# A change to a kernel

A Trainium2 kernel in raw Bass. Each change is traced through the code before it is run; then its result is given, and at the end why.

## The inputs

From the reference program:

~~~python
kernel_name = 'mk_audio_tower_d1_tok_audfeat256_r4_a49ae5'
~~~

The reference program's inputs, by name, type and shape:

~~~text
x: float32 [32, 4, 250]
L0_tok_W1: float32 [64, 4]
L0_tok_b1: float32 [64]
L0_tok_W2: float32 [64, 64]
L0_tok_b2: float32 [64]
L0_tok_W3: float32 [64, 4]
L0_tok_b3: float32 [64]
L0_tok_W4: float32 [64, 64]
L0_tok_b4: float32 [64]
L0_attn_e: float32 [4, 512, 64]
L0_attn_p: float32 [512, 64]
L0_attn_ln_scale: float32 [64]
L0_attn_W_q: float32 [8, 64, 64]
L0_attn_W_k: float32 [8, 64, 64]
L0_attn_W_v: float32 [8, 64, 64]
L0_attn_W_o: float32 [64, 512]
L0_attn_gamma: float32 [1, 8, 1, 1]
L0_ffn_gate_w: float32 [64, 16]
L0_ffn_gate_b: float32 [16]
L0_ffn_w1: float32 [16, 64, 128]
L0_ffn_b1: float32 [16, 128]
L0_ffn_w2: float32 [16, 128, 64]
L0_ffn_b2: float32 [16, 64]
L0_ffn_gamma: float32 [64]
L0_ffn_beta: float32 [64]
~~~

## The kernel

This version passes the check below. Parts that the changes do not touch are left out, as marked.

~~~python
from contextlib import ExitStack
import numpy as np
import concourse.bass as bass
from concourse import mybir
ALU = mybir.AluOpType
ACT = mybir.ActivationFunctionType
AX = mybir.AxisListType
F32 = mybir.dt.float32
F32R = mybir.dt.float32r
BF16 = mybir.dt.bfloat16
ds = bass.ds
B, D_IN, L = 32, 4, 250
D = 64
H = 8
E = 16
F = 128
G = 16
R = 128 // E
STEPS = 8
T = L // 2
PAIRS = B // 2
C = 2 * L
CH = 4
NCHUNK = PAIRS * CH
LANES = 4
ROUNDS = 2
LP = PAIRS // (ROUNDS * LANES)
EPS = 1e-5
BIG = 3.0e38
PARTS = 3
XROWS = PARTS * PARTS * D_IN
AROWS = XROWS + PARTS
HALF = 64
XK = HALF + AROWS
ONES2 = 1.0019378662109375
Q_ROW, ONE_ROW, K_ROW, S_ROWS = 64, 80, 96, 112
C_IDENT = 0
C_W1, C_W2, C_MS1, C_MS2 = 128, 129, 130, 131
C_IND = 132
C_II = C_IND + H
C_COLS = C_II + D
def constants():
    c = np.zeros((128, C_COLS), np.float32)
    c[:, C_IDENT:C_IDENT + 128] = np.eye(128)
    for half in (0, HALF):
        for part in range(1, PARTS):
            rows = slice(half + part, half + XROWS, PARTS)
            for r in (rows, half + XROWS + part):
                c[r, C_W1] = -1.0
                c[r, C_W2] = -1.0 if part == 2 else 0.0
    c[64:, C_MS1] = -1.0
    c[Q_ROW + H:Q_ROW + 2 * H, C_MS2] = -1.0
    c[K_ROW + H:K_ROW + 2 * H, C_MS2] = -1.0
    c[:, C_II:C_II + D] = np.tile(np.eye(D), (2, 1))
# ... lines 55 to 58 left out
def build(nc, cst, xin, xparts, aw1, aw2, cw1, cw2, w24, wqT, wkT, wvT, woT, wq, wk, gam, lns,
          gw, gb, w1, b1, w2, b2, fg, fb, out):
    with ExitStack() as ctx:
        def sb(name, shape, dt=F32):
            return ctx.enter_context(nc.sbuf_tensor(name, shape, dt))
        def sem(name):
            return ctx.enter_context(nc.semaphore(name))
        def f32(ap):
            return ap.bitcast(F32)
        bank = [ctx.enter_context(nc.psum_tensor(f"bank{i}", [128, 512], F32)) for i in range(8)]
# ... lines 69 to 107 left out
        def phase(*tensors):
            with ExitStack() as scope:
                return [[scope.enter_context(nc.sbuf_tensor(f"{name}{j}", shape, dt)) for j in range(n)]
                        for name, n, shape, dt in tensors]
        st_a, st_b, sh0, sh1, miu, (xa,), (xw,), (x_in,), (x_res,), (x_part,), (wqv_sb,), (wko_sb,), (wraw,), (b1m,), (b2p,), \
            (awt,), (awr,) = phase(
            ("st_a", LANES, [128, 2, L + 1], F32), ("st_b", LANES, [128, 2, L + 1], F32),
            ("sh0_", LANES, [128, 2, L], F32), ("sh1_", LANES, [128, 2, L], F32), ("miu", LANES, [128, C], F32),
            ("xa", 1, [128, PAIRS * C], BF16), ("xw", 1, [128, PAIRS // 2 * C], BF16),
            ("x_in", 1, [128, 2, L], F32), ("x_res", 1, [128, 2, L], F32), ("x_part", 1, [128, 2, PARTS, L], BF16),
            ("wqv_sb", 1, [128, H, 128], F32), ("wko_sb", 1, [128, H, 64], F32),
            ("wraw", 1, [128, 4, H * D], F32), ("b1m", 1, [128, G], F32), ("b2p", 1, [128, G, D], F32),
            ("awt", 1, [XK, 3, 2, D], F32), ("awr", 1, [XK, 2, 2, D], BF16))
        m1, s2, u_sb, sq, sq2, prob, y_att = phase(
            ("m1_", 2, [128, H, C], F32R), ("s2_", 2, [S_ROWS, C], F32R), ("u", 2, [T, CH, H * D], F32), ("sq", 2, [T, H, D], F32),
            ("sq2_", 2, [T, H, D // 2], F32),
            ("prob", PROBS, [T, 2, 2, L], F32), ("y_att", 2, [128, L], F32))
        relu_sb, gated, (y_moe,), (y_low,), (y_high,), (yt,), (yh,), (stats2,), (yz,), (res,), wb = phase(
            ("relu", 3, [128, C], F32), ("gated", 8, [128, C], F32), ("y_moe", 1, [128, C], F32), ("y_low", 1, [128, C], F32),
# ... lines 127 to 139 left out
        b_ln, b_inv, b_hc, b_z, b_xn, b_sum = (sem(n) for n in ("b_ln", "b_inv", "b_hc", "b_z", "b_xn", "b_sum"))
        b_xt, b_rnd, b_s1 = sem("b_xt"), sem("b_rnd"), sem("b_s1")
        b_pj, b_ev, b_red, b_gl = (sem(n) for n in ("b_pj", "b_ev", "b_red", "b_gl"))
        b_dup = [sem(f"b_dup{u}") for u in range(4)]
        b_qkw, b_qt, b_rnd2, b_s2, b_row = (sem(n) for n in ("b_qkw", "b_qt", "b_rnd2", "b_s2", "b_row"))
        b_sc, b_exp, b_cap, b_pv = sem("b_sc"), sem("b_exp"), sem("b_cap"), sem("b_pv")
        b_y, b_f, b_half, b_res = sem("b_y"), sem("b_f"), sem("b_half"), sem("b_res")
        c_ln, c_hn, c_xt, c_s1, c_lg, c_gate, c_e, c_wt, c_wbs = (
            sem(n) for n in ("c_ln", "c_hn", "c_xt", "c_s1", "c_lg", "c_gate", "c_e", "c_wt", "c_wbs"))
# ... lines 149 to 151 left out
        def full(t):
            return t[tuple(slice(None) for _ in t.shape)]
        def gate_count(p, n):
            first = min(n, 13) + max(0, n - 16)
            return n if p == 0 else GATE + (p - 1) * (GATE - 3) + first
        def wait(eng, s, value):
            if not (isinstance(value, int) and value <= 0):
                eng.wait_ge(s, value)
        W_LOADS = [(wqv_sb[0:64, :, :], wqT), (wko_sb[0:64, :, :], wkT),
                   (wqv_sb[64:128, :, :], wvT), (wko_sb[64:128, :, :], woT)]
        A_LOADS = [(c_sb, cst), (aw1_sb, aw1), (aw2_sb, aw2), (cw1_sb, cw1), (cw2_sb, cw2),
                   (w24_sb, w24), (gam_sb, gam)]
        B_LOADS = [(wraw[:, 0, :], wq), (wraw[:, 1, :], wk), (lns_sb, lns), (gw_sb, gw), (gb_sb, gb),
                   (w1_sb, w1), (b1_sb, b1), (w2_sb, w2), (b2raw, b2), (fg_sb, fg), (fb_sb, fb)]
        def steps(step):
            for p in range(PAIRS + 2):
                step(p, p % 2, 0 <= p - 2, 0 <= p - 1 < PAIRS, p < PAIRS, p + 1 < PAIRS)
        def first_step(p):
            return p == 0
        def lane_out(j):
            return bank[2 * j + 1][0:T, :].rearrange("p (c a d) -> p a c d", c=CH, a=2)
        def tokens_a(j, i):
            return h_all[:, 2 * LANES * CH * i:2 * LANES * CH * (i + 1), :]\
                .rearrange("p (a k c) d -> p a k c d", a=2, k=LANES)[:, :, j, :, :]
        def is_g(k):
            return k >= 8 and k % 2 == 0
        def units(v):
            return range(0) if v == 0 else range(3 * (v - 1), 3 * v) if v < 3 else range(2 * v, 2 * v + 2)
        def valid(q):
            return 0 <= q < PAIRS
        def wait_read(eng, q, g):
            n_act = sum(k <= g for k in ACT_GROUPS)
            if g in ACT_GROUPS:
                wait(eng, c_relu, len(ACT_GROUPS) * q + n_act)
            else:
                wait(eng, c_gated, (G - len(ACT_GROUPS)) * q + g + 1 - n_act)
        def wait_gated(eng, q, g):
            if g in ACT_GROUPS:
                wait(eng, c_gatep, len(ACT_GROUPS) * q + sum(k <= g for k in ACT_GROUPS))
            else:
                wait_read(eng, q, g)
        def up_bank(g):
            return bank[4 + g % 4]
        block = ctx.enter_context(nc.Block())
        @block.sync
        def _(sp):
# ... lines 198 to 202 left out
            def replicate(dst, half, rev, p0, n, s, d0):
                cols = slice(p0 * C, (p0 + n) * C)
                src = xparts[rev, :, :].rearrange("p (d c) -> (p d) c", d=D_IN)[:, cols]
                sp.dma_start(dst[half:half + XROWS, d0 * C:(d0 + n) * C],
                             src.unsqueeze(1).to_broadcast([PARTS * D_IN, PARTS, n * C])).then_inc(s, 16)
# ... lines 208 to 215 left out
            def duplicate(p, j, u):
                sp.wait_ge(b_ev, 16 * p + 9 + 2 * u)
                for a in range(2):
                    sp.dma_start(f32(m1[j][64 - 64 * a:128 - 64 * a, 2 * u + a, :]),
                                 f32(m1[j][64 * a:64 * a + 64, 2 * u + a, :])).then_inc(b_dup[u], 16)
            def step_b(p, j, old2, old, new, ln):
                if new:
                    duplicate(p, j, 0)
                    duplicate(p, j, 1)
                    sp.wait_ge(b_s2, p + 1)
                    wait(sp, b_sc, 16 * (p - 1))
                    for k in range(2):
                        sp.dma_start(f32(m2[j][ONE_ROW + k:ONE_ROW + k + 1, :, :]),
                                     f32(s2[j][Q_ROW + k * H:Q_ROW + (k + 1) * H, :])).then_inc(b_row, 16)
                    duplicate(p, j, 2)
                    duplicate(p, j, 3)
            steps(step_b)
            for i in range(PAIRS):
                sp.wait_ge(c_pout, i + 1)
                sp.dma_start(out[ds(i * 2, 2), :, :].rearrange("b (k t) d -> t (b k) d", k=2), res[:, :, :])\
                    .then_inc(c_out, 16)
            sp.wait_ge(c_out, 16 * PAIRS)
        @block.gpsimd
        def _(gp):
            count = [0]
            def done(ins):
                count[0] += 1
                ins.then_inc(s_prepg, 1)
                gp.wait_ge(s_prepg, count[0])
# ... lines 245 to 290 left out
            def wide(t):
                return t.unsqueeze(2).to_broadcast([T, CH, D])
            def centred(p, s_out):
                gp.tensor_tensor(hc[:, :, :], h_all[:, ds(p * CH, CH), :], wide(aggr[:, :, 0]), ALU.subtract)\
                    .then_inc(s_out, 1)
            def b_scales(p):
# ... lines 297 to 318 left out
                gp.tensor_tensor(xn[:, :, :, :], z[:, :, :].unsqueeze(2).to_broadcast([T, CH, 2, D]),
                                 lns4, ALU.mult).then_inc(b_xn, 1)
            def step_b(p, j, old2, old, new, ln):
                if first_step(p):
                    b_scales(0)
                if new:
                    for k in range(8):
                        q = k % 2
                        gp.wait_ge(b_ev, 16 * p + k + 1)
                        wait(gp, b_red, 8 * p + k - 1)
                        gp.tensor_tensor(sq2[q][:, :, :], sq[q][:, :, 0:D // 2], sq[q][:, :, D // 2:D], ALU.add)\
                            .then_inc(b_sum, 1)
                    gp.wait_ge(b_red, 8 * p + 8)
                    wait(gp, b_qt, p)
                    gp.tensor_tensor(
                        qkw[:, :, Q_ROW:Q_ROW + 2 * H].rearrange("p c (a h) -> p c a h", a=2),
                        qk[:, :, 0, :].unsqueeze(2).to_broadcast([T, CH, 2, H]), gneg4, ALU.mult).then_inc(b_qkw, 1)
                    gp.tensor_tensor(
                        qkw[:, :, K_ROW:K_ROW + 2 * H].rearrange("p c (a h) -> p c a h", a=2),
                        qk[:, :, 1, :].unsqueeze(2).to_broadcast([T, CH, 2, H]), gneg4, ALU.mult).then_inc(b_qkw, 1)
                if ln:
                    b_scales(p + 1)
            steps(step_b)
            def c_scales(q):
                if valid(q):
                    gp.wait_ge(c_ln, 2 * q + 2)
                if valid(q - 4):
                    gp.wait_ge(c_fin, 2 * (q - 4) + 2)
                wait(gp, c_hn, min(q, PAIRS))
                wait(gp, c_yz, q - 4)
                gp.tensor_scalar(cneg[:, :, :], cagg[:, :, :, 0], -1.0, None, ALU.mult)
# ... lines 350 to 354 left out
            def gate_group(q, g):
                n = len(ACT_GROUPS) * q + ACT_GROUPS.index(g)
                gp.wait_ge(c_relu, n + 1)
                gp.wait_ge(c_wbs, q + 1)
                wait(gp, c_dn, 8 * q + g // 2 - 3)
                gp.tensor_tensor(gated[g % 8][:, :], relu_sb[n % 3][:, :], wb[q % 2][:, :], ALU.mult).then_inc(c_gatep, 1)
            def c_total(q):
                gp.wait_ge(c_yl, q + 1)
                gp.wait_ge(c_yh, q + 1)
                wait(gp, c_f, q)
                gp.tensor_tensor(y_moe[:, :], y_low[:, :], y_high[:, :], ALU.add).then_inc(c_y, 1)
# ... lines 366 to 378 left out
            def step_c(p):
                c_scales(p + 1)
                for n, g in enumerate(ACT_GROUPS):
                    if valid(p - 1):
                        gate_group(p - 1, g)
                    if n == 2 and valid(p - 2):
                        c_total(p - 2)
                    if n in (3, 4) and valid(p - 3):
                        c_result(p - 3, n - 3)
            for p in range(-1, PAIRS + 3):
                step_c(p)
        @block.scalar
        def _(act):
# ... lines 392 to 395 left out
            act.wait_ge(a_xin, 16)
            for dst, src in W_LOADS:
                act.dma_start(full(dst), full(src)).then_inc(ld_w, 16)
            def evac(j, i, k):
                act.wait_ge(a_mm[j], i * STEPS + k + 1)
                ps = bank[2 * j][:, 0:C].rearrange("p (b l) -> p b l", b=2)
                if k < STEPS - 1:
                    act.activation(st_a[j][:, :, 1:L + 1], ps, ACT.Relu).then_inc(a_sa[j], 1)
                else:
                    wait(act, a_c[j], i)
                    act.activation(sh0[j][0:64, :, 1:L], ps[0:64, :, 0:L - 1], ACT.Relu)
                    act.activation(sh1[j][64:128, :, 0:L - 1], ps[64:128, :, L - 2::-1], ACT.Relu)\
                        .then_inc(a_sa[j], 1)
            def body_a(i):
                for k in range(STEPS):
                    for j in range(LANES):
                        evac(j, i, k)
                for j in range(0, LANES, 2):
                    act.wait_ge(a_c[j], i + 1)
                    wait(act, a_t[j], i)
                    act.activation(miu[j][:, :], bank[2 * j][:, 0:C], ACT.Relu).then_inc(a_miu[j], 1)
                for j in range(1, LANES, 2):
                    act.wait_ge(a_t[j], i + 1)
                    act.activation(tokens_a(j, i), lane_out(j), ACT.Copy).then_inc(a_h[j], 1)
            def round_b(p, j):
                act.wait_ge(b_xt, p + 1)
                wait(act, b_s1, p)
                act.activation(rnd1[:, :], bank[0][:, 0:C], ACT.Copy).then_inc(b_rnd, 1)
                if first_step(p):
                    act.wait_ge(s_prepg, PREP_G)
                wait(act, b_sc, 16 * (p - 1))
                act.activation(s2[j][0:64, :], bank[0][0:64, 0:C], ACT.Copy).then_inc(b_rnd, 1)
            act.wait_ge(s_prepg, PREP_GA)
            for i in range(ROUNDS):
                body_a(i)
            round_b(0, 0)
            def evac_y(p, b):
                act.wait_ge(b_pv, 8 * p + 4 * b + 4)
                wait(act, b_f, p)
                act.activation(y_att[b][:, :], bank[1][:, 0:L], ACT.Copy).then_inc(b_y, 1)
            def step_b(p, j, old2, old, new, ln):
                def exps(v, c):
                    n = 2 * v + c
                    n += 16 * (p - 1)
                    act.wait_ge(b_sc, n + 1)
                    wait(act, b_pv, 8 * (p - 1) + v - 3)
                    act.activation(prob[v % PROBS][:, :, c, :], bank[5 + n % 3][0:T, 0:C].rearrange("p (h l) -> p h l", h=2),
                                   ACT.Exp).then_inc(b_exp, 1)
                def unit(k):
                    src = bank[2 + k % 3]
                    act.wait_ge(b_pj, 16 * p + k + 1)
                    if is_g(k):
                        wait(act, b_sc, 16 * (p - 1))
                        for a in range(2):
                            last = act.activation(m1[j][64 * a:64 * a + 64, k - 8 + a, :],
                                                  src[64 * a:64 * a + 64, 0:C], ACT.Copy)
                        last.then_inc(b_ev, 1)
                    elif k < 8:
                        wait(act, b_sum, 8 * p + k - 1)
                        act.activation(sq[k % 2][:, :, :], src[0:T, :].rearrange("p (h d) -> p h d", h=H), ACT.Square)\
                            .then_inc(b_ev, 1)
                    else:
                        wait(act, b_pv, 8 * (p - 1))
                        act.activation(u_sb[j][:, (k - 8) // 2, :], src[0:T, :], ACT.Copy).then_inc(b_ev, 1)
                for v in range(8):
                    if new and v == 0 and not first_step(p):
                        round_b(p, j)
                    rest = list(units(v)) if new else []
                    for c in range(2):
                        if old:
                            exps(v, c)
                        if rest:
                            unit(rest.pop(0))
                    if v == 0 and old2:
                        evac_y(p - 2, 1)
                    if v == 4 and old:
                        evac_y(p - 1, 0)
                    for k in rest:
                        unit(k)
                    if new and v == 5:
                        act.wait_ge(b_qt, p + 1)
                        wait(act, b_s2, p)
                        act.activation(rnd2[64:S_ROWS, :], bank[0][64:S_ROWS, 0:C], ACT.Copy).then_inc(b_rnd2, 1)
                    if p == PAIRS:
                        start_c(v)
            def start_c(v):
                if v == 0:
                    normed(0)
                    tokens_c(0)
                else:
                    slot_c(0, v - 1)
            def step_b_tail(p, j, old2, old, new, ln):
                if p == PAIRS + 1:
                    evac_y(p - 2, 1)
                else:
                    step_b(p, j, old2, old, new, ln)
            def tokens_c(q):
                act.wait_ge(c_xt, q + 1)
                act.activation(cs1[q % 3][:, :], bank[2][:, 0:C], ACT.Copy).then_inc(c_s1, 1)
            def normed(q):
                act.wait_ge(c_inv, 3 * q + 3)
                wait(act, c_xt, q)
                wait(act, c_half, q - 3)
                for c in range(CH):
                    last = act.activation(cxn[q % 4][:, c, :, :], h_all[:, q * CH + c, :].unsqueeze(1).to_broadcast([T, 2, D]),
                                          ACT.Identity, bias=cnb[:, 0, c:c + 1], scale=cinv[:, 0, c:c + 1])
                last.then_inc(c_hn, 1)
            def result(q):
                act.wait_ge(c_inv, 3 * (q + 4) + 3)
                wait(act, c_gres, 2 * q - 1)
                for c in range(CH):
                    last = act.activation(yz[:, 0, c, :], yt[:, c, :], ACT.Identity, bias=cnb[:, 1, c:c + 1],
                                          scale=cinv[:, 1, c:c + 1])
                last.then_inc(c_yz, 1)
            def slot_c(p, v):
                q = p - 1
                if v == 3 and valid(p - 2):
                    act.wait_ge(c_dn, 8 * (p - 2) + 8)
                    wait(act, c_y, p - 2)
                    act.activation(y_low[:, :], bank[0][:, 0:C], ACT.Copy).then_inc(c_yl, 1)
                    act.activation(y_high[:, :], bank[1][:, 0:C], ACT.Copy).then_inc(c_yh, 1)
                if v == 4 and valid(p):
                    act.wait_ge(c_gate, gate_count(p, GATE_D))
                    if p == 0:
                        act.activation(top[:, 7, :], top[:, 6, :], ACT.Exp).then_inc(c_e, 1)
                    else:
                        act.activation(top[:, 9, :], top[:, 6, :], ACT.Sigmoid, scale=-1.0)
                        act.activation(top[:, 10, :], top[:, 6, :], ACT.Sigmoid).then_inc(c_e, 1)
                for g in (2 * v, 2 * v + 1):
                    if valid(q) and g in ACT_GROUPS:
                        n = len(ACT_GROUPS) * q + ACT_GROUPS.index(g)
                        act.wait_ge(c_up, 8 * q + v + 1)
                        wait(act, c_gatep, n - 2)
                        act.activation(relu_sb[n % 3][:, :], up_bank(g)[:, 0:C], ACT.Relu, bias=b1_sb[:, g:g + 1])\
                            .then_inc(c_relu, 1)
                if v == 1 and valid(p + 1):
                    normed(p + 1)
                if v == 5 and valid(p - 3):
                    result(p - 3)
                if v == 3 and valid(p + 1):
                    tokens_c(p + 1)
                if v == 6 and valid(p):
                    act.wait_ge(c_wt, p + 1)
                    wait(act, c_gated, (G - len(ACT_GROUPS)) * (p - 1))
                    wait(act, c_gatep, len(ACT_GROUPS) * (p - 1))
                    act.activation(wb[p % 2][:, :], bank[3][:, 0:C], ACT.Copy).then_inc(c_wbs, 1)
            steps(step_b_tail)
            slot_c(0, 7)
            for p in range(1, PAIRS + 3):
                for v in range(8):
                    slot_c(p, v)
        @block.vector
        def _(dve):
            count = [0]
            def done(ins):
                count[0] += 1
                ins.then_inc(s_prep, 1)
                dve.wait_ge(s_prep, count[0])
# ... lines 554 to 572 left out
            def weights():
                dve.tensor_scalar(g2[:, :], gam_sb[:, :], 2.0, None, ALU.mult)
                dve.tensor_scalar(gneg[:, :], gam_sb[:, :], -1.0, None, ALU.mult)
                done(dve.tensor_scalar(cap_lo[:, :], gam_sb[:, :], 0.0, None, ALU.is_lt))
                done(dve.tensor_scalar(cap_hi[:, :], cap_lo[:, :], BIG, 1.0, ALU.mult, ALU.add))
                dve.wait_ge(s_wprod, 1)
                dve.tensor_tensor(wraw[:, 2, :].rearrange("p (h d) -> p h d", h=H),
                                  bank[6][:, :].rearrange("p (h d) -> p h d", h=H),
                                  g2[:, :].unsqueeze(2).to_broadcast([128, H, D]), ALU.mult)
                done(dve.tensor_copy(wraw[:, 3, :], bank[7][:, :]))
                assert count[0] == PREP_W
            def evac(j, i, k):
                dve.wait_ge(a_mm[j], i * STEPS + k + 1)
                ps = bank[2 * j + 1][:, 0:C].rearrange("p (b l) -> p b l", b=2)
                if k < STEPS - 1:
                    dve.tensor_scalar(st_b[j][:, :, 1:L + 1], ps, 0.0, None, ALU.max).then_inc(a_sb[j], 1)
                else:
                    wait(dve, a_c[j], i)
                    dve.tensor_scalar(sh1[j][0:64, :, 1:L], ps[0:64, :, 0:L - 1], 0.0, None, ALU.max)
                    dve.tensor_scalar(sh0[j][64:128, :, 0:L - 1], ps[64:128, :, L - 2::-1], 0.0, None, ALU.max)\
                        .then_inc(a_sb[j], 1)
            def body_a(i):
                for k in range(STEPS):
                    for j in range(LANES):
                        evac(j, i, k)
                    if i == 1 and k == 4:
                        dve.wait_ge(a_h[0], 1)
                        norm(0, b_ln)
                for j in range(1, LANES, 2):
                    dve.wait_ge(a_c[j], i + 1)
                    wait(dve, a_t[j], i)
                    dve.tensor_scalar(miu[j][:, :], bank[2 * j][:, 0:C], 0.0, None, ALU.max).then_inc(a_miu[j], 1)
                for j in range(0, LANES, 2):
                    dve.wait_ge(a_t[j], i + 1)
                    dve.tensor_copy(tokens_a(j, i), lane_out(j)).then_inc(a_h[j], 1)
            def norm(p, s_ln):
                norm_stats(p, s_ln)
                norm_aggr(p, s_ln)
            def norm_stats(p, s_ln):
                for c in range(CH):
                    last = dve.bn_stats(stats[:, c, :], h_all[:, ds(p * CH + c, 1), :])
                last.then_inc(s_ln, 1)
            def norm_aggr(p, s_ln):
                dve.wait_ge(s_ln, 2 * p + 1)
                wait(dve, b_xn if s_ln is b_ln else c_hn, p)
                dve.memset(spare[:, :], 0.0)
                for c in range(CH):
                    last = dve.bn_aggr(aggr[:, c, :], stats[:, c, :])
                last.then_inc(s_ln, 1)
            def stack_b(p, j):
                dve.wait_ge(b_rnd, 2 * p + 2)
                wait(dve, b_sc, 16 * (p - 1))
                dve.scalar_tensor_tensor(s1[j][:, :], f32(rnd1[:, :]), c_sb[:, C_MS1:C_MS1 + 1],
                                         bank[0][:, 0:C], ALU.mult, ALU.add).then_inc(b_s1, 1)
            weights()
            dve.wait_ge(s_prepg, PREP_GA)
            for i in range(ROUNDS):
                body_a(i)
            stack_b(0, 0)
            for j in range(LANES):
                dve.wait_ge(a_h[j], ROUNDS)
            def residual(p, k):
                rows = h_all[:, ds(p * CH, CH), :]
                part = bank[0][0:T, :].rearrange("p (c a d) -> p c a d", c=CH, a=2)[:, :, k, :]
                if k == 0:
                    dve.wait_ge(b_f, p + 1)
                    dve.tensor_tensor(z2[:, :, :], part, rows, ALU.add).then_inc(b_half, 1)
                else:
                    dve.wait_ge(b_half, p + 1)
                    dve.tensor_tensor(rows, part, z2[:, :, :], ALU.add).then_inc(b_res, 1)
            def step_b(p, j, old2, old, new, ln):
                def caps(v, hh):
                    h = (2 * v + hh) % H
                    dve.wait_ge(b_exp, 16 * (p - 1) + 2 * v + 2)
                    part = prob[v % PROBS][:, hh, :, :]
                    dve.tensor_scalar(part, part, cap_hi[0:T, h:h + 1], cap_lo[0:T, h:h + 1], ALU.min, ALU.max)\
                        .then_inc(b_cap, 1)
                def unit(k):
                    if 2 <= k < 10:
                        n = k - 2
                        if n == 0:
                            wait(dve, b_qkw, 2 * p)
                        dve.wait_ge(b_sum, 8 * p + n + 1)
                        dve.tensor_reduce(qk[:, n // 2, n % 2, :], sq2[n % 2][:, :, :], AX.X, ALU.add)\
                            .then_inc(b_red, 1)
                    if is_g(k):
                        dve.wait_ge(b_ev, 16 * p + k + 1)
                        for a in range(2):
                            rows, h = slice(64 * a, 64 * a + 64), k - 8 + a
                            last = dve.tensor_tensor(m2[j][0:64, h, :], bank[2 + k % 3][rows, 0:C],
                                                     f32(m1[j][rows, h, :]), ALU.subtract)
                        last.then_inc(b_gl, 1)
                if p == PAIRS - 1:
                    wait(dve, b_xn, PAIRS)
                    c_stats(0)
                    c_aggr(0)
                for v in range(8):
                    if new and v == 0 and not first_step(p):
                        stack_b(p, j)
                    rest = list(units(v)) if new else []
                    for c in range(2):
                        if old2 and v == 3 and c == 0:
                            residual(p - 2, 1)
                        if rest:
                            unit(rest.pop(0))
                        if old:
                            caps(v, c)
                    for k in rest:
                        unit(k)
                    if v == 2 and old2:
                        residual(p - 2, 0)
                    if new and v == 5:
                        dve.wait_ge(b_rnd2, p + 1)
                        dve.scalar_tensor_tensor(s2[j][64:S_ROWS, :], f32(rnd2[64:S_ROWS, :]),
                                                 c_sb[64:S_ROWS, C_MS2:C_MS2 + 1], bank[0][64:S_ROWS, 0:C],
                                                 ALU.mult, ALU.add).then_inc(b_s2, 1)
                    if ln and v == 0:
                        norm_stats(p + 1, b_ln)
                    if ln and v == 1:
                        norm_aggr(p + 1, b_ln)
                    if p == PAIRS:
                        start_c(v)
            def start_c(v):
                if 0 < v < 7:
                    for g in (2 * v - 2, 2 * v - 1):
                        group_c(0, g)
            def c_stats(q):
                for c in range(CH):
                    last = dve.bn_stats(stats[:, c, :], h_all[:, q * CH + c, :])
                last.then_inc(c_ln, 1)
            def c_aggr(q):
                dve.wait_ge(c_ln, 2 * q + 1)
                wait(dve, c_inv, 3 * q)
                for c in range(CH):
                    last = dve.bn_aggr(cagg[:, 0, c, :], stats[:, c, :])
                last.then_inc(c_ln, 1)
            def step_b_tail(p, j, old2, old, new, ln):
                if p == PAIRS + 1:
                    pass
                else:
                    step_b(p, j, old2, old, new, ln)
            def gate_step(p, n):
                def done(ins):
                    ins.then_inc(c_gate, 1)
                def wide(t):
                    return t.unsqueeze(2).to_broadcast([T, CH, E])
                dsc = desc[:, :].unsqueeze(1).to_broadcast([T, CH, E])
                if n == 0:
                    dve.wait_ge(c_lg, p + 1)
# ... lines 722 to 728 left out
                if n in (1, 7):
                    done(dve.tensor_reduce(top[:, 2 * k, :], src, AX.X, ALU.max))
                if n in (2, 9):
                    done(dve.tensor_tensor(lg[:, 1, :, :], src, wide(top[:, 2 * k, :]), ALU.is_equal))
                if n in (3, 10):
                    done(dve.tensor_tensor(lg[:, 5, :, :], lg[:, 1, :, :], dsc, ALU.mult))
                if n in (4, 11):
                    done(dve.tensor_reduce(top[:, 2 * k + 1, :], lg[:, 5, :, :], AX.X, ALU.max))
                if n in (5, 12):
                    done(dve.tensor_tensor(lg[:, 2 + 2 * k, :, :], lg[:, 5, :, :], wide(top[:, 2 * k + 1, :]),
# ... lines 739 to 759 left out
            def fused(q, g):
                dve.wait_ge(c_up, 8 * q + g // 2 + 1)
                dve.wait_ge(c_wbs, q + 1)
                wait(dve, c_dn, 8 * q + g // 2 - 3)
                dve.scalar_tensor_tensor(gated[g % 8][:, :], up_bank(g)[:, 0:C], nb1[:, g:g + 1], wb[q % 2][:, :],
                                         ALU.max, ALU.mult).then_inc(c_gated, 1)
            def with_input(q, k):
                part = bank[2][0:T, :].rearrange("p (c a d) -> p c a d", c=CH, a=2)[:, :, k, :]
                if k == 0:
                    dve.wait_ge(c_f, q + 1)
                    dve.wait_ge(c_hn, q + 1)
                    dve.tensor_tensor(yh[:, :, :], part, cxn[q % 4][:, :, 0, :], ALU.add).then_inc(c_half, 1)
                else:
                    dve.wait_ge(c_half, q + 1)
                    wait(dve, c_yz, q)
                    dve.tensor_tensor(yt[:, :, :], part, yh[:, :, :], ALU.add).then_inc(c_yt, 1)
            def result(q):
                dve.wait_ge(c_yt, q + 1)
                wait(dve, c_inv, 3 * (q + 4))
                for c in range(CH):
                    last = dve.bn_stats(stats2[:, c, :], yt[:, c, :])
                last.then_inc(c_fin, 1)
                dve.wait_ge(c_fin, 2 * q + 1)
                for c in range(CH):
                    last = dve.bn_aggr(cagg[:, 1, c, :], stats2[:, c, :])
                last.then_inc(c_fin, 1)
            GATE_AT_0 = {2: (0,), 3: (1, 2, 3), 4: (4, 5, 6), 5: (7, 8, 9), 6: (10, 11), 7: (12, 13, 14), 8: (15, 16),
                         9: (17,)}
            GATE_AT = {2: (0,), 3: (1, 2, 3), 4: (4, 5, 6), 5: (7, 8, 9), 6: (10, 11), 7: (12, 16), 8: (17,)}
            def group_c(p, g):
# ... lines 790 to 799 left out
                if p == 1 and g in (3, 4):
                    residual(PAIRS - 1, g - 3)
                if valid(p):
                    for n in (GATE_AT_0 if p == 0 else GATE_AT).get(g, ()):
# ... lines 804 to 809 left out
            for g in range(12, 16):
                group_c(0, g)
            for p in range(1, PAIRS + 2):
                for g in range(16):
                    group_c(p, g)
        @block.tensor
        def _(pe):
# ... lines 817 to 824 left out
            def xterms(j, i, k):
                p0 = (2 * i * LANES + j) * C
                p1, q = p0 + LANES * C, (i * LANES + j) * C
                lo, hi = slice(0, AROWS), slice(HALF, XK)
                a, b = bank[2 * j], bank[2 * j + 1]
                x1 = xw[:, q:q + C] if k % 2 else xa[:, p1:p1 + C]
                pe.matmul(a[0:64, 0:C], acw[lo, 0, :], xa[lo, p0:p0 + C], start=True, stop=k == 0)
                pe.matmul(b[64:128, 0:C], acw[hi, 0, :], xa[hi, p0:p0 + C], start=True, stop=k == 0)
                pe.matmul(a[64:128, 0:C], acw[lo, 0, :], x1[lo, :], start=True, stop=k == 0)
                return pe.matmul(b[0:64, 0:C], acw[hi, 0, :], x1[hi, :], start=True, stop=k == 0)
            def states(j):
                lo, hi = slice(0, 64), slice(64, 128)
                for src, cols in ((st_a[j], lo), (st_b[j], hi)):
                    for rows, dst in ((lo, bank[2 * j]), (hi, bank[2 * j + 1])):
                        last = pe.matmul(dst[cols, 0:C].rearrange("p (b l) -> p b l", b=2), w24_sb[rows, 0, :],
                                         src[rows, :, 0:L], start=False, stop=True)
                return last
# ... lines 842 to 852 left out
                    if k == 1:
                        pe.wait_ge(a_xw[i], 32)
                    xterms(j, i, k)
                    states(j).then_inc(a_mm[j], 1)
            def outputs(j, i):
                p0 = (2 * i * LANES + j) * C
                dst = bank[2 * j]
                pe.wait_ge(a_sa[j], i * STEPS + STEPS)
                pe.wait_ge(a_sb[j], i * STEPS + STEPS)
                for h, sh in ((0, sh0[j]), (1, sh1[j])):
                    pe.matmul(dst[64 * h:64 * h + 64, 0:C].rearrange("p (b l) -> p b l", b=2), w24_sb[:, 1, :],
                              sh[:, :, :], start=True, stop=False)
                for h in range(2):
                    x = xa[0:XK, p0 + h * LANES * C:p0 + h * LANES * C + C]
                    last = pe.matmul(dst[64 * h:64 * h + 64, 0:C], acw[:, 1, :], x, start=False, stop=True)
                last.then_inc(a_c[j], 1)
            def body_a(i):
                for k in range(STEPS):
                    for j in range(LANES):
                        step_a(j, i, k)
                for j in range(LANES):
                    outputs(j, i)
                for j in range(LANES):
                    pe.wait_ge(a_miu[j], i + 1)
                    for c in range(CH):
                        last = pe.transpose(bank[2 * j + 1][0:T, c * 128:(c + 1) * 128], miu[j][:, c * T:(c + 1) * T],
                                            ident)
                    last.then_inc(a_t[j], 1)
                    if i == ROUNDS - 1 and j == 0:
                        tokens_b(0)
            def tokens_b(p):
                pe.wait_ge(b_xn, p + 1)
                wait(pe, b_s2, p)
                for c in range(CH):
                    last = pe.transpose(bank[0][:, c * T:(c + 1) * T],
                                        xn[:, c, :, :].rearrange("p a d -> p (a d)"), ident[0:T, 0:T])
                last.then_inc(b_xt, 1)
            for i in range(ROUNDS):
                body_a(i)
            def products(p, v, jj, hh):
                b = v // 4
                pe.wait_ge(b_cap, 16 * p + 2 * v + hh + 1)
                if hh == 0:
                    if v == 0:
                        pe.wait_ge(b_ev, 16 * (p + 1))
                    if v % 4 == 0:
                        wait(pe, b_y, 2 * p + b)
                h = (2 * v + hh) % H
                for c in range(2):
                    last = pe.matmul(bank[1][64 * c:64 * c + 64, 0:L], u_sb[jj][:, 2 * b + c, h * D:(h + 1) * D],
                                     prob[v % PROBS][:, hh, c, :], start=h == 0, stop=h == H - 1)
                if hh == 1:
                    last.then_inc(b_pv, 1)
            def fold_b(p):
                pe.wait_ge(b_y, 2 * p + 2)
                for c in range(CH):
                    last = pe.transpose(bank[0][0:T, c * 128:(c + 1) * 128],
                                        y_att[c // 2][:, (c % 2) * T:(c % 2 + 1) * T], ident)
                last.then_inc(b_f, 1)
            def step_b(p, j, old2, old, new, ln):
                o = 1 - j
                def scores(v, c):
                    b, hp, n = v // 4, v % 4, 16 * (p - 1) + 2 * v + c
                    wait(pe, b_exp, n - 2)
                    if v < 4 and c == 0:
                        pe.wait_ge(b_gl, 4 * (p - 1) + hp + 1)
                        pe.wait_ge(b_dup[hp], 32 * p)
                    cols = slice((2 * b + c) * T, (2 * b + c + 1) * T)
                    ps = bank[5 + n % 3][0:T, 0:C].rearrange("p (h l) -> p h l", h=2)
                    pe.matmul(ps, s1[o][:, cols], m1[o][:, 2 * hp:2 * hp + 2, b * L:(b + 1) * L],
                              start=True, stop=False)
                    pe.matmul(ps, s2[o][:, cols], m2[o][:, 2 * hp:2 * hp + 2, b * L:(b + 1) * L],
                              start=False, stop=True).then_inc(b_sc, 1)
                def unit(k):
                    dst = bank[2 + k % 3]
                    if k < 3:
                        wait(pe, b_ev, 16 * p)
                        wait(pe, b_gl, 4 * p)
                        if first_step(p) and k == 0:
                            for n in range(LANES):
                                pe.wait_ge(a_h[n], ROUNDS)
                    elif is_g(k - 3):
                        pe.wait_ge(b_gl, 4 * p + (k - 11) // 2 + 1)
                    else:
                        pe.wait_ge(b_ev, 16 * p + k - 2)
                    if k == 0:
                        pe.wait_ge(b_s1, p + 1)
                    c, q = (k // 2, k % 2) if k < 8 else ((k - 8) // 2, 2)
                    for hi_lo, first in ((0, True), (1, False)):
                        if not is_g(k):
                            w = (wqku_hi, wqku_lo)[hi_lo]
                            last = pe.matmul(dst[0:T, :], s1[j][:, c * T:(c + 1) * T], w[:, q, :],
                                             start=first, stop=not first)
                        else:
                            w = (wg_hi, wg_lo)[hi_lo]
                            last = pe.matmul(dst[:, 0:C], w[:, (k - 8) * 64:(k - 6) * 64],
                                             s1[j][:, :], start=first, stop=not first)
                    last.then_inc(b_pj, 1)
                for v in range(8):
                    if new and v == 0 and not first_step(p):
                        tokens_b(p)
                    if old and v == 0:
                        pe.wait_ge(b_row, 32 * p)
                    rest = list(units(v)) if new else []
                    for c in range(2):
                        if old:
                            scores(v, c)
                        if rest:
                            unit(rest.pop(0))
                    for k in rest:
                        unit(k)
                    for n in (v - 2, v - 1) if v % 2 == 0 else ():
                        for hh in range(2):
                            if v == 0 and old2:
                                products(p - 2, n + 8, j, hh)
                            if v > 0 and old:
                                products(p - 1, n, o, hh)
                    if old2 and v == 1:
                        if new:
                            pe.wait_ge(b_s1, p + 1)
                        fold_b(p - 2)
                    if new and v == 5:
                        pe.wait_ge(b_qkw, 2 * p + 2)
                        wait(pe, b_res, p - 1)
                        for c in range(CH):
                            last = pe.transpose(bank[0][0:S_ROWS, c * T:(c + 1) * T], qkw[:, c, :], ident[0:T, 0:T])
                        last.then_inc(b_qt, 1)
                    if p == PAIRS:
                        start_c(v)
            def start_c(v):
                if v == 0:
                    pe.wait_ge(b_ev, 16 * PAIRS)
                    tokens_c(0)
                else:
                    slot_c(0, v - 1)
            def step_b_tail(p, j, old2, old, new, ln):
                if p == PAIRS + 1:
                    for n in (6, 7):
                        for hh in range(2):
                            products(p - 2, n, j, hh)
                else:
                    step_b(p, j, old2, old, new, ln)
            LO, HI = slice(0, 64), slice(64, 128)
            def up(q, v):
                if v == 0:
                    pe.wait_ge(c_s1, q + 1)
                for g in (2 * v, 2 * v + 1):
                    wait_read(pe, *((q, g - 4) if g >= 4 else (q - 1, g + 12)))
                for cols in (LO, HI):
                    for g, rows in ((2 * v, LO), (2 * v + 1, HI)):
                        last = pe.matmul(up_bank(g)[cols, 0:C], w1_sb[rows, g, cols], cs1[q % 3][rows, :],
                                         start=True, stop=True)
                last.then_inc(c_up, 1)
            def extra(q):
                pe.wait_ge(c_wbs, q + 1)
                for cols, part in ((LO, slice(0, L)), (HI, slice(L, C))):
                    for rows, y in ((LO, bank[0]), (HI, bank[1])):
                        pe.matmul(y[cols, part], b2f[rows, :], wb[q % 2][rows, part], start=False, stop=False,
                                  skip_group_check=True)
            def down(q, v):
                if v == 0 and q == 0:
                    pe.wait_ge(b_res, PAIRS)
                for g in (2 * v, 2 * v + 1):
                    wait_gated(pe, q, g)
                for rows, y, copied in ((LO, bank[0], c_yl), (HI, bank[1], c_yh)):
                    if v == 0:
                        wait(pe, copied, q)
                    for g, cols in ((2 * v, LO), (2 * v + 1, HI)):
                        last = pe.matmul(y[cols, 0:C], w2_sb[rows, g, :], gated[g % 8][rows, :],
                                         start=v == 0, stop=v == 7, skip_group_check=True)
                last.then_inc(c_dn, 1)
            def logits(p):
                pe.wait_ge(c_s1, p + 1)
                wait(pe, c_wbs, p)
                for c in range(CH):
                    for lo, hi in ((0, 64), (64, T)):
                        last = pe.matmul(bank[3][lo:hi, c * E:(c + 1) * E], cs1[p % 3][LO, c * T + lo:c * T + hi],
                                         gw_sb[:, :], start=True, stop=True)
                last.then_inc(c_lg, 1)
            def tokens_c(q):
                pe.wait_ge(c_hn, q + 1)
                wait(pe, c_yt, q - 3)
                for c in range(CH):
                    last = pe.transpose(bank[2][:, c * T:(c + 1) * T],
                                        cxn[q % 4][:, c, :, :].rearrange("p a d -> p (a d)"), ident[0:T, 0:T])
                last.then_inc(c_xt, 1)
            def weights_c(p):
                pe.wait_ge(c_gate, gate_count(p, GATE))
                wait(pe, c_wbs, p)
                for c in range(CH):
                    last = pe.transpose(bank[3][:, c * T:(c + 1) * T],
                                        wtok[:, c, :, :].rearrange("p e r -> p (e r)"), ident[0:T, 0:T])
                last.then_inc(c_wt, 1)
            def fold_c(q):
                pe.wait_ge(c_y, q + 1)
                pe.wait_ge(c_s1, min(q + 4, PAIRS))
                for c in range(CH):
                    last = pe.transpose(bank[2][0:T, c * 128:(c + 1) * 128], y_moe[:, c * T:(c + 1) * T], ident)
                last.then_inc(c_f, 1)
            def slot_c(p, v):
                if valid(p - 1):
                    up(p - 1, v)
                if p == 1 and v == 1:
                    fold_b(PAIRS - 1)
                if v == 0 and valid(p):
                    logits(p)
                if v == 3:
                    if valid(p + 1):
                        tokens_c(p + 1)
                if v == 6:
                    if valid(p):
                        weights_c(p)
                    if valid(p - 2):
                        fold_c(p - 2)
                if v < 3 and valid(p - 2):
                    down(p - 2, v + 5)
                if v >= 3 and valid(p - 1):
                    down(p - 1, v - 3)
                if v == 3 and valid(p - 1):
                    extra(p - 1)
            pe.wait_ge(s_prepg, PREP_G)
            steps(step_b_tail)
            slot_c(0, 7)
            for p in range(1, PAIRS + 2):
                for v in range(8):
                    slot_c(p, v)
SPLIT = 4
PREP_A = 5
PREP_W = 8
PREP_GX = 4
PREP_GA = PREP_GX + 6 * LANES
PREP_G = PREP_GA + 36
GATE_D = 9
PROBS = 4
ACT_GROUPS = (1, 4, 6, 9, 12, 14)
GATE = 18
def kernel(**inputs):
    import concourse.bacc as bacc
    from concourse.bass_utils import run_bass_kernel_spmd
    def a(name):
        return np.asarray(inputs[name])
    def rows(x, n):
        return np.broadcast_to(x[None], (n,) + x.shape)
    def stacked(w, bias, halves):
        o = np.zeros((XK, D), np.float32)
        for r in range(halves):
            if w is not None:
                o[r * HALF:r * HALF + XROWS] = np.tile(np.repeat(w.T, PARTS, axis=0), (PARTS, 1))
            o[r * HALF + XROWS:r * HALF + AROWS] = bias
        return o
    x = a("x").transpose(1, 0, 2).reshape(D_IN * B, L)
    W2T, W4T = a("L0_tok_W2").T, a("L0_tok_W4").T
    w_q, w_k, w_v = a("L0_attn_W_q"), a("L0_attn_W_k"), a("L0_attn_W_v")
    qT, kT, vT = (w.transpose(2, 0, 1) for w in (w_q, w_k, w_v))
    oT = a("L0_attn_W_o").reshape(D, H, D).transpose(2, 1, 0)
    w1 = a("L0_ffn_w1").reshape(E, D, G, R)
    arrays = {
        "cst": constants(),
        "xin": np.stack([x, x[:, ::-1]], axis=1),
        "aw1": stacked(a("L0_tok_W1"), a("L0_tok_b1"), 2),
        "aw2": stacked(None, a("L0_tok_b2"), 2),
        "cw1": stacked(a("L0_tok_W3"), a("L0_tok_b3"), 1),
        "cw2": stacked(None, a("L0_tok_b4"), 1),
        "w24": np.stack([np.tile(W2T, (2, 1)), np.tile(W4T, (2, 1))], axis=1),
        "wqT": np.concatenate([qT, qT], axis=2),
        "wkT": kT,
        "wvT": np.concatenate([vT, vT], axis=2),
        "woT": oT,
        "wq": np.tile(w_q.transpose(1, 0, 2).reshape(D, H * D), (2, 1)),
        "wk": np.tile(w_k.transpose(1, 0, 2).reshape(D, H * D), (2, 1)),
        "gam": rows(a("L0_attn_gamma").reshape(H), 128),
        "lns": rows(a("L0_attn_ln_scale"), T),
        "gw": a("L0_ffn_gate_w"),
        "gb": rows(a("L0_ffn_gate_b"), T),
        "w1": np.tile(w1.transpose(1, 2, 0, 3).reshape(D, G, 128), (2, 1, 1)),
        "b1": a("L0_ffn_b1").reshape(E, G, R).transpose(0, 2, 1).reshape(128, G),
        "w2": a("L0_ffn_w2").reshape(E, G, R, D).transpose(0, 2, 1, 3).reshape(128, G, D),
        "b2": np.repeat(a("L0_ffn_b2"), R, axis=0),
        "fg": rows(a("L0_ffn_gamma"), T),
        "fb": rows(a("L0_ffn_beta"), T),
    }
    nc = bacc.Bacc("TRN2", target_bir_lowering=False, num_devices=1)
    ins, args = {}, {}
    for name, v in arrays.items():
        v = np.ascontiguousarray(v)
        ins[f"in_{name}"] = v
        args[name] = nc.dram_tensor(f"in_{name}", v.shape, mybir.dt.from_np(v.dtype), kind="ExternalInput").ap()
    out = nc.dram_tensor("out", (B, L, D), F32, kind="ExternalOutput").ap()
    xparts = nc.dram_tensor("xparts", (2, PARTS, D_IN * B * L), BF16, kind="Internal").ap()
    build(nc, **args, xparts=xparts, out=out)
    r = run_bass_kernel_spmd(nc, [ins], core_ids=[0])
    return r.results[0]["out"]
~~~

## The check

Each version is built for the chip and then run in the instruction-level simulator with its race detector on. The run must end, and the outputs must be finite and agree with the reference within bounds. A version can fail by a data race, a semaphore race, a deadlock, NaN or inf, wrong values, a read of memory that it has not written, or a refusal by the build. The simulator fills memory that was never written with NaN and refuses most reads of bytes that still belong to an earlier tile.

## Change 1, to the kernel above

~~~diff
--- before.py
+++ after.py
@@ -432,14 +432,14 @@
             def evac_y(p, b):
                 act.wait_ge(b_pv, 8 * p + 4 * b + 4)
                 wait(act, b_f, p)
-                act.activation(y_att[b][:, :], bank[1][:, 0:L], ACT.Copy).then_inc(b_y, 1)
+                act.activation(y_att[b][:, :], bank[1][:, Y_COLS * b:Y_COLS * b + L], ACT.Copy).then_inc(b_y, 1)
             def step_b(p, j, old2, old, new, ln):
                 def exps(v, c):
                     n = 2 * v + c
                     n += 16 * (p - 1)
                     act.wait_ge(b_sc, n + 1)
-                    wait(act, b_pv, 8 * (p - 1) + v - 3)
-                    act.activation(prob[v % PROBS][:, :, c, :], bank[5 + n % 3][0:T, 0:C].rearrange("p (h l) -> p h l", h=2),
+                    wait(act, b_pv, 8 * (p - 1) + v - PROBS + 1)
+                    act.activation(prob[(8 * (p - 1) + v) % PROBS][:, :, c, :], bank[5 + n % 3][0:T, 0:C].rearrange("p (h l) -> p h l", h=2),
                                    ACT.Exp).then_inc(b_exp, 1)
                 def unit(k):
                     src = bank[2 + k % 3]
@@ -466,9 +466,9 @@
                             exps(v, c)
                         if rest:
                             unit(rest.pop(0))
-                    if v == 0 and old2:
+                    if v == 3 and old2:
                         evac_y(p - 2, 1)
-                    if v == 4 and old:
+                    if v == 6 and old:
                         evac_y(p - 1, 0)
                     for k in rest:
                         unit(k)
@@ -644,7 +644,7 @@
                 def caps(v, hh):
                     h = (2 * v + hh) % H
                     dve.wait_ge(b_exp, 16 * (p - 1) + 2 * v + 2)
-                    part = prob[v % PROBS][:, hh, :, :]
+                    part = prob[(8 * (p - 1) + v) % PROBS][:, hh, :, :]
                     dve.tensor_scalar(part, part, cap_hi[0:T, h:h + 1], cap_lo[0:T, h:h + 1], ALU.min, ALU.max)\
                         .then_inc(b_cap, 1)
                 def unit(k):
@@ -671,7 +671,7 @@
                         stack_b(p, j)
                     rest = list(units(v)) if new else []
                     for c in range(2):
-                        if old2 and v == 3 and c == 0:
+                        if old2 and v == 5 and c == 0:
                             residual(p - 2, 1)
                         if rest:
                             unit(rest.pop(0))
@@ -679,7 +679,7 @@
                             caps(v, c)
                     for k in rest:
                         unit(k)
-                    if v == 2 and old2:
+                    if v == 4 and old2:
                         residual(p - 2, 0)
                     if new and v == 5:
                         dve.wait_ge(b_rnd2, p + 1)
@@ -889,6 +889,10 @@
                 last.then_inc(b_xt, 1)
             for i in range(ROUNDS):
                 body_a(i)
+            def batch(n0):
+                for n in range(max(n0, 0), min(n0 + BATCH, 8 * PAIRS)):
+                    for hh in range(2):
+                        products(n // 8, n % 8, n // 8 % 2, hh)
             def products(p, v, jj, hh):
                 b = v // 4
                 pe.wait_ge(b_cap, 16 * p + 2 * v + hh + 1)
@@ -896,11 +900,12 @@
                     if v == 0:
                         pe.wait_ge(b_ev, 16 * (p + 1))
                     if v % 4 == 0:
-                        wait(pe, b_y, 2 * p + b)
+                        wait(pe, b_y, 2 * p + b - 1)
                 h = (2 * v + hh) % H
                 for c in range(2):
-                    last = pe.matmul(bank[1][64 * c:64 * c + 64, 0:L], u_sb[jj][:, 2 * b + c, h * D:(h + 1) * D],
-                                     prob[v % PROBS][:, hh, c, :], start=h == 0, stop=h == H - 1)
+                    last = pe.matmul(bank[1][64 * c:64 * c + 64, Y_COLS * b:Y_COLS * b + L],
+                                     u_sb[jj][:, 2 * b + c, h * D:(h + 1) * D],
+                                     prob[(8 * p + v) % PROBS][:, hh, c, :], start=h == 0, stop=h == H - 1)
                 if hh == 1:
                     last.then_inc(b_pv, 1)
             def fold_b(p):
@@ -961,15 +966,10 @@
                             unit(rest.pop(0))
                     for k in rest:
                         unit(k)
-                    for n in (v - 2, v - 1) if v % 2 == 0 else ():
-                        for hh in range(2):
-                            if v == 0 and old2:
-                                products(p - 2, n + 8, j, hh)
-                            if v > 0 and old:
-                                products(p - 1, n, o, hh)
-                    if old2 and v == 1:
-                        if new:
-                            pe.wait_ge(b_s1, p + 1)
+                    n = 8 * (p - 1) + v
+                    if old and n % BATCH == 0:
+                        batch(n - BATCH)
+                    if old2 and v == 3:
                         fold_b(p - 2)
                     if new and v == 5:
                         pe.wait_ge(b_qkw, 2 * p + 2)
@@ -987,9 +987,7 @@
                     slot_c(0, v - 1)
             def step_b_tail(p, j, old2, old, new, ln):
                 if p == PAIRS + 1:
-                    for n in (6, 7):
-                        for hh in range(2):
-                            products(p - 2, n, j, hh)
+                    batch((8 * PAIRS - 1) // BATCH * BATCH)
                 else:
                     step_b(p, j, old2, old, new, ln)
             LO, HI = slice(0, 64), slice(64, 128)
@@ -1083,7 +1081,9 @@
 PREP_GA = PREP_GX + 6 * LANES
 PREP_G = PREP_GA + 36
 GATE_D = 9
-PROBS = 4
+PROBS = 6
+BATCH = 3
+Y_COLS = 256
 ACT_GROUPS = (1, 4, 6, 9, 12, 14)
 GATE = 18
 def kernel(**inputs):
~~~

### Trace

1. Hunks in order.
- `evac_y`: the ScalarE read of `bank[1]` moves to columns `256*b` onward.
- `exps`: `prob` is indexed by the global unit number mod 6, and the `b_pv` wait becomes `8*(p-1)+v-5`.
- ScalarE: `evac_y(p-2,1)` moves from v=0 to v=3, and `evac_y(p-1,0)` from v=4 to v=6.
- `caps`: the same `prob` index. DVE: `residual(…,1)` moves to v=5 and `residual(…,0)` to v=4.
- TensorE: `batch` is added; `products` waits `b_y` for one less and writes two column ranges of `bank[1]`.
- TensorE loop: the paired products are replaced by batches of three, `fold_b` moves to v=3, and its `b_s1` wait is removed. The tail runs `batch(126)`.
- Constants: `PROBS` 6, `BATCH` 3, `Y_COLS` 256.

2. Is every unit produced exactly once? `n = 8*(p-1)+v`, and at n%3==0 `batch(n-3)` runs. n=0 gives `range(0,0)`. n=3 covers 0..2, n=6 covers 3..5, n=9 (p=2, v=1) covers 6..8. The last in the loop is n=126, covering 123..125. The tail gives `(127)//3*3 = 126`, covering 126 and 127. All 128 units run once and in order. The u buffer is `n//8 % 2`, the parity with which ScalarE wrote `u_sb[j]`. Closed.

3. Is a `prob` slot reused too early? Unit n overwrites the slot of n-6 and must wait for n-5 completed units. The wait is exactly `8*(p-1)+v-6+1 = n-5`, and writer, `caps` and `products` use the same index. Closed by that wait.

4. Could slots deadlock? At TensorE index n, `scores` needs the exps of unit n-1, which need `b_pv >= n-6`. Before the batch at n, at least n-3 units were issued. For n=6: three units are done, and exps(5) needs 0. The batch itself waits for `b_cap` of unit n-1, whose scores precede it. At the last trip, n=126, exps(125) needs 120, and 123 units are already issued. No cycle.

5. Do the moved evacuations deadlock? Step p=2 has n0=8. ScalarE v=3 `evac_y(0,1)` waits `b_pv >= 8`; unit 7 is in the batch at n=9, v=1. Generally the batch holding unit n0-1 is issued by v=2. `evac_y(p-1,0)` at v=6 waits for n0+4 units; the batch holding n0+3 is issued at v=6 at the latest, after both scores of v=6 and TensorE units 12 and 13. Their waits on `b_ev` and `b_gl` concern k=9 and k=10, served earlier by ScalarE and DVE. No cycle.

6. Bank 0 ordering. `fold_b(p-2)` overwrites what `stack_b` reads, and its `b_s1` wait was removed. With `new`, `unit(0)` runs at v=1 and executes `pe.wait_ge(b_s1, p + 1)`, before v=3. At p=PAIRS there is no new `stack_b`. `residual(…,0)` at v=4 waits for `b_f`, and `residual(…,1)` at v=5 precedes the DVE wait on `b_rnd2`; TensorE's v=5 transposes wait `b_res` for p-1. `y_att` reuse is closed by `wait(act, b_f, p)`. `u_sb[j]` is refilled after `b_pv >= 8*(p-1)`, which is reached by v=2. Closed.

7. Space: two more `prob` buffers add 8,000 bytes per partition. The middle phase sums to 32000+4000+16384+4096+2048+24000+2000 = 84,528 bytes. The first phase, whose scope is freed likewise, sums to about 91.5 KB, so it remains the larger of these two. The buffers before `prob` keep their offsets. The enlarged `prob` overlaps first-phase weight buffers, but it is first written in step p=1, after preparation. The third phase is partly left out. Columns 256..505 end below 512, inside the bank, in fp32. Legal.

8. Do the accumulation groups in bank 1 harm each other? Half b=1 opens with `start=h == 0`, which clears bits over the whole bank in the written quadrants, not data. Half 0 already had its `stop=h == H - 1` matmuls, and nothing more accumulates there. Units run in order, so the groups do not interleave. Half 0's data survives.

9. Can TensorE write `bank[1]` while ScalarE reads it? The two halves are different columns of one bank and all four quadrants. Run p=0's values. At step p=1, v=6, TensorE runs `batch(3)`: units 3, 4, 5. Unit 3, hh=1, has h=7, stops the first half and increments `b_pv` to 4. Unit 4 is `products(0,4,0,0)`: b=1, wait value `2*0+1-1 = 0`, skipped by `wait`. Its `b_cap >= 9` is no wait on the evacuation, because `caps` there waits for `b_exp >= 10`, which ScalarE's exps(4,1) raises at v=4, before the evacuation at v=6. It writes `bank[1][64c:64c+64, 256:506]`, followed by unit 5.

10. Meanwhile ScalarE at v=6 has finished exps(6,0), unit(12), exps(6,1), unit(13), and runs `evac_y(0,0)`: `b_pv >= 4`, then a read of `bank[1][:, 0:250]`. That wait is met at unit 3's completion, exactly when units 4 and 5 stream into the same bank. Does any semaphore order them? The `b_y` increment comes after the read; TensorE first demands `b_y >= 1` at unit 8 (`2*1+0-1`). So units 4 to 7 have no order with the read. The earlier form demanded `b_y >= 1` before unit 4.

11. Does a middle trip repeat it? For `evac_y(1,0)` the threshold is 12, reached by unit 11, the last of batch 9..11, issued at n=12. Unit 12 is issued at n=15 and waits `b_y >= 2`, not 3, so again no wait names that read. For `evac_y(2,1)`, threshold 24, unit 24 in batch 24..26, issued at n=27 (p=4, v=3), waits only for `b_y >= 5` and can write columns 0..249 while columns 256..505 are read. The hazard is recurrent.

12. Do disjoint columns excuse it? The Trainium skill's PSUM page says that a TensorE write and a ScalarE read on one bank and quadrant at once collide even at disjoint columns; reads come back wrong, and guarding must go by bank and quadrant. The address split therefore does not order anything.

13. Weighing: values, slot counts, deadlock and bounds close. The fault met first is at p=1, v=6, where ScalarE's read of bank 1 and TensorE's units 4 and 5 are unordered and start from the same event. Forecast: the race check reports a PSUM bank conflict on `bank[1]`. The remaining doubt is whether the detector works by bank rather than by bytes.

Verdict before the run: it fails with a data race (chance of passing: 17 in 100).

### Result

The version failed with a data race.

~~~text
PsumBankConflict: PSUM bank conflict (core 0): Activation READ(bank1) and the earlier PE WRITE(bank1) both use PSUM bank 1, partitions 0-31, and nothing orders them: the earlier instruction is PE instruction #687 and engine Activation is only synchronized with PE instructions through #680.
Prior Instruction I-8685 :  PE Matmult wait:S[b_cap]>=12 out=[dt.float32@bank1_set+256:[[512, 64], [1, 250]]] in=[dt.float32@prob5_set+500:[[1000, 125], [1, 250]], dt.float32@u0_set+1216:[[2048, 125], [1, 64]]] start_tensor_calc=False stop_tensor_calc=False tile_size=(128, 64) tile_position=(0, 0) 
Current Instruction I-2317 : ACT Activation wait:S[b_pv]>=4 out=[dt.float32@y_att0_set:[[250, 128], [1, 250]]] in=[dt.float32@bank1_set:[[512, 128], [1, 250]], 0, 1, 0] func=ActivationFunctionType.Copy  update:S[b_y]++1
~~~

## Trying a fix

Steps 9 and 10 found it. The Activation read, `b_pv` >= 4 into `y_att0`, is `evac_y(0, 0)`; the PE write at `bank1_set+256`, `b_cap` >= 12, `prob5`, is unit 5, hh=1, c=0. Each half must await the preceding evacuation, which must therefore accompany its batch.

~~~diff
--- before.py
+++ after.py
@@ -467,10 +467,11 @@
                         if rest:
                             unit(rest.pop(0))
-                    if v == 3 and old2:
-                        evac_y(p - 2, 1)
-                    if v == 6 and old:
-                        evac_y(p - 1, 0)
                     for k in rest:
                         unit(k)
+                    n = 8 * (p - 1) + v
+                    if old and n % BATCH == 0:
+                        for m in range(max(n - BATCH, 0), n):
+                            if m % 4 == 3:
+                                evac_y(m // 8, m % 8 // 4)
                     if new and v == 5:
                         act.wait_ge(b_qt, p + 1)
@@ -901,5 +902,5 @@
                         pe.wait_ge(b_ev, 16 * (p + 1))
                     if v % 4 == 0:
-                        wait(pe, b_y, 2 * p + b - 1)
+                        wait(pe, b_y, 2 * p + b)
                 h = (2 * v + hh) % H
                 for c in range(2):
~~~

Units 4 and 8 now wait for `b_y` >= 1 and 2, so no write meets a read in bank 1. With evacuations left at v=3, unit 8 at p=2, v=1 would deadlock. Placed after the units of its own batch's slot, each needs only work that TensorE issues earlier. The tail keeps the last one; buffers are unchanged. The main remaining risk is a hidden ordering fault from the moved `fold_b` or the larger `prob`. Chance of passing: 87 in 100.

The patched version passed the check.

The pass confirms the two hunks together, in the simulator; the patched version was not run on a chip. The patch cures the fault: the wait supplies the order and the moved evacuations let it be met. It gives up writing one half of bank 1 before the other is read, and the fixed v=3 and v=6 positions: evacuations in the loop now follow their batch. `PROBS`, `BATCH` and the separate columns stay. Neither hunk was tested alone.

## Why change 1 failed

The rule is on the Trainium skill's PSUM page: two engines must be kept apart by bank and quadrant, even at disjoint columns. Before the change, `wait(pe, b_y, 2 * p + b)` made the first unit of every half, after the very first, wait for the evacuation of the half before it.

A chip could be harmed too: by that page an overlap raises `PSUM_COLLISION` and readers mostly get wrong data.

The trace in hindsight. The forecast was right. Steps 9 and 10 decided it, and they name the read and the unit in the message.

Step 10 is false in "units 4 to 7 have no order with the read". Only units 4 and 5 are free. Units 6 and 7 come in the batch at n=9, after TensorE's `unit(0)` of p=2 has waited for `b_ev` >= 32; that count needs ScalarE's unit 15 at v=7, queued behind `evac_y(0,0)` on a FIFO engine.

Step 11's two further cases, `evac_y(1,0)` and `evac_y(2,1)`, hold by the code, though no run shows them. The result settles step 13's doubt: the detector goes by bank and partitions, not bytes. The patched version restores the wait for step 11's places as well.

To carry over. When a change splits one PSUM bank into column halves and loosens the wait between writer and reader, check that each new write is still ordered, directly or through a chain of other waits, with the other engine's read of that bank and quadrant. Then check that the restored wait can be met in the issue order.
